# A change to a kernel

A Trainium2 kernel in raw Bass. Each change is traced through the code before it is run; then its result is given, and at the end why.

## The inputs

The reference program's inputs, by name, type and shape:

~~~text
x: float32 [32, 256, 320]
ctx_2048: float32 [32, 77, 512]
L0_xattn_to_q_w: float32 [320, 320]
L0_xattn_to_k_w: float32 [512, 320]
L0_xattn_to_v_w: float32 [512, 320]
L0_xattn_to_k_object_w: float32 [512, 320]
L0_xattn_to_v_object_w: float32 [512, 320]
L0_xattn_to_k_others_w: float32 [512, 320]
L0_xattn_to_v_others_w: float32 [512, 320]
L0_xattn_to_k_ip_w: float32 [512, 320]
L0_xattn_to_v_ip_w: float32 [512, 320]
L0_xattn_to_out_w: float32 [320, 320]
L0_xattn_to_out_b: float32 [320]
L1_xattn_Wq: float32 [320, 320]
L1_xattn_Wk: float32 [320, 512]
L1_xattn_Wv: float32 [320, 512]
L1_xattn_Wk_ip: float32 [320, 512]
L1_xattn_Wv_ip: float32 [320, 512]
L1_xattn_Wo: float32 [320, 320]
L1_xattn_bo: float32 [320]
~~~

## The kernel

This version passes the check below. Parts that the changes do not touch are left out, as marked.

~~~python
from contextlib import ExitStack
import numpy as np
import concourse.bass as bass
from concourse import mybir
F32 = mybir.dt.float32
F32R = mybir.dt.float32r
ALU = mybir.AluOpType
ACT = mybir.ActivationFunctionType
AX = mybir.AxisListType
NB, SQ, C, L, CC = 32, 256, 320, 77, 512
H, D = 20, 16
TOK = NB * SQ
N = 512
NCH = TOK // N
NU = 2 * NCH
# ... lines 16 to 22 left out
XR = 5
# ... lines 24 to 37 left out
def build(nc, a):
    with ExitStack() as ctx:
        def sb(name, shape, dt=F32):
            return ctx.enter_context(nc.sbuf_tensor(name, shape, dt))
        def sem(name):
            return ctx.enter_context(nc.semaphore(name))
# ... lines 44 to 46 left out
        Wv = sb("Wv", [128, 2, 4, C], F32R)
        X32 = sb("X32", [128, XR, 3, N])
# ... lines 49 to 68 left out
        On = sb("On", [128, 3, N])
# ... lines 70 to 77 left out
        Zt = small[96:128, :]
        bias = sb("bias", [128, 2, 3])
        pA = ctx.enter_context(nc.psum_tensor("pA", [128, 4, N], F32))
        pR = ctx.enter_context(nc.psum_tensor("pR", [128, NR, N], F32))
        k_pe, v_pe, q_pe, x_pe, mt_pe, s_pe, pv_pe, o_pe = (
            sem(f"s_{n}_pe") for n in ("k", "v", "q", "x", "mt", "s", "pv", "o"))
        w_hi, x_hi, q_half, k_half, v_half, mt_copied, p_done, o_hi = (
            sem(f"s_{n}") for n in ("w_hi", "x_hi", "q_half", "k_half", "v_half", "mt_copied", "p_done", "o_hi"))
        q_summed, k_summed, r_done, r_last, o_tail, neg_done, zeros = (
            sem(f"s_{n}") for n in ("q_summed", "k_summed", "r_done", "r_last", "o_tail", "neg_done", "zeros"))
# ... lines 88 to 93 stand in the diff
        v_copied = [sem(f"s_v_copied{t}") for t in range(3)]
        q_hi = [[sem(f"s_q_hi{m}_{i}") for i in range(2)] for m in range(3)]
        o_raw = [[sem(f"s_o_raw{k}_{i}") for i in range(2)] for k in range(NG)]
        pads, c_hi, c_lo, x_lo, o_mul, o_lo, nulls = (
            sem(f"s_{n}") for n in ("pads", "c_hi", "c_lo", "x_lo", "o_mul", "o_lo", "nulls"))
        w_lo = {n: sem(f"s_w_lo_{n}") for n in ("Wk", "Wv", "Wq", "Wo")}
        d_mask, d_ident, d_bias, d_neg, d_c = (sem(f"d_{n}") for n in ("mask", "ident", "bias", "neg", "c"))
        d_va = [sem(f"d_va{i}") for i in range(2)]
        d_zg, d_rw, d_rb = (sem(f"d_{n}") for n in ("zg", "rw", "rb"))
        d_on = [sem(f"d_on{r}") for r in range(2)]
        d_zt, d_rwt, d_rbt, d_ont = (sem(f"d_{n}") for n in ("zt", "rwt", "rbt", "ont"))
        d_w = {n: sem(f"d_{n}") for n in ("Wk", "Wv", "Wq", "Wo")}
        d_x = [sem(f"d_x{i}") for i in range(XR)]
        d_y = [sem(f"d_y{i}") for i in range(XR)]
        whole = P[:, :, :, :].rearrange("p a b c -> p (a b c)")
        WROW = {"Wk": 4, "Wv": 4, "Wq": 3, "Wo": 3}
        WAT = {"Wk": 0, "Wv": 4 * C, "Wq": 8 * C}
# ... lines 111 to 120 left out
        def recips(u, part):
            if u >= NU - 3:
                old = Wk[:, :, :].rearrange("p k c -> p (k c)") if u == NU - 3 else Wv[:, :, :, :].rearrange("p s k c -> p (s k c)")
# ... lines 124 to 129 left out
        at = {}
        def mark(kind, *key):
            count[kind] = count.get(kind, 0) + 1
            at[(kind,) + key] = count[kind]
        def all_of(kind, i):
            return max(v for k, v in at.items() if k[0] == kind and k[1] == i)
        def psum(b):
            return pR[:, b, :] if b < NR else pA[:, b - NR, :]
        slot = {}
# ... lines 139 to 142 left out
        def _(pe):
            ring = [None] * (2 * NR)
            four = None
            def take(key, b, *readers):
# ... lines 147 to 150 left out
                slot[key] = b
                return psum(b)
            def take_four(freed, value):
# ... lines 154 to 160 left out
                four = (freed, value)
# ... lines 162 to 194 left out
            def V(w, t, bank):
                if w >= NW:
                    return
                pe.wait_ge(c_lo, w + 1)
                if w % (NW // 2) == 0:
                    weights("Wv", w // (NW // 2))
                mark("V", w, t)
                p = take(("V", w, t), bank, (v_copied[t], w + 1))
                if t == 2:
                    for k in range(4):
                        pe.matmul(p[0:116, 0:C], CS[:, k, 256:372], Wv[:, 0, k, :], start=(k == 0), stop=(k == 3),
                                  skip_group_check=True)
                    for k in range(4):
                        f = pe.matmul(p[0:52, 0:C], CHI[:, k, 256:L4], Wv[:, 1, k, :], start=False, stop=(k == 3),
                                      skip_group_check=True)
                    f.then_inc(v_pe, 1)
                    return
                out = p[0:KT[t], 0:C]
                keys = slice(128 * t, 128 * t + KT[t])
                for k in range(4):
                    for i, (c, s) in enumerate(((0, 0), (0, 1), (1, 0))):
                        f = pe.matmul(out, (CHI, CLO)[c][:, k, keys], Wv[:, s, k, :],
                                      start=(k == 0 and i == 0), stop=(k == 3 and i == 2))
                f.then_inc(v_pe, 1)
# ... lines 219 to 235 left out
            def Q(u, m, bank):
                if u >= NU:
                    return
                first = u == 0 and m == 0
                if first:
                    pe.wait_ge(w_hi, WORDER.index("Wq0") + 1)
                elif u % NCH == 0:
                    weights("Wq", u // NCH)
                mark("Q", u, m)
                p = take(("Q", u, m), bank, (q_lo[m], u + 1) if m < 2 else (q_summed, u + 1))
                if m == 2:
                    pe.wait_ge(x_hi, u + 1)
                    for i, s in enumerate((0, 1, 3, 4, 2)):
                        if s == 3:
                            pe.wait_ge(x_lo, 2 * u + 1)
                        if s == 2:
                            pe.wait_ge(x_lo, 2 * u + 2)
                        f = pe.matmul(p[:, :], Wq[:, s % 3, 256:384], XS[:, s, :], start=(i == 0), stop=(i == 4))
                    f.then_inc(q_pe, 1)
                    return
                pe.wait_ge(x_lo, 2 * u + 2)
                project(p, Wq, XS, m, rounded_first=first).then_inc(q_pe, 1)
            def max_rows(u, bank):
                for part in range(3):
                    pe.wait_ge(x_max[part], NG * u + NG)
                if u == 0:
                    pe.wait_ge(d_ident, 16)
                p = take(("MX", u), bank, (mt_copied, u + 1))
                pe.transpose(p[:, 0:128], Mx[:, 0, :], ident[:, :])
                pe.transpose(p[:, 128:256], Mx[:, 1, :], ident[:, :]).then_inc(mt_pe, 1)
            def run(u, k, n, first, second):
                def take_pair(b, i):
# ... lines 268 to 271 left out
                    slot["X", n, k, i] = b
# ... lines 273 to 353 left out
            def PV_last(k, o_bank=None, z_bank=None):
# ... lines 355 to 364 left out
                for what in ("OL", "ZL"):
                    bank = psum(slot[what, m])
# ... lines 367 to 377 left out
                                          start=first, stop=True, skip_group_check=True)
                f.then_inc(pv_pe, 1)
            def spend(bank, products):
                p = take(("spent",), bank)
                for i in range(products):
                    pe.matmul(p[:, :], Wk[:, 0, 256:384], Wk[:, 1, 0:N], start=True, stop=True)
            def out(u, m, bank):
                if u < 0:
                    spend(bank, 8 if m < 2 else 5)
                    return
                if u % NCH == 0:
                    weights("Wo", u // NCH)
                mark("O", u, m)
                freed = (y_done[m], (1 + (m == 2)) * (u + 1))
                if u == NU - 1:
                    p = take(("O", u, m), bank, freed)
                    ready = {0: (l_hi, 1), 1: (l_hi, 2), 2: (l_tail, 1), 3: (l_lo, 1), 4: (l_lo, 2)} if m == 0 else None
                    project(p, Wo, XS, m, ready).then_inc(o_pe, 1)
                    return
                pe.wait_ge(o_tail, u + 1)
                pe.wait_ge(o_lo, u + 1)
                p = take(("O", u, m), bank, freed)
                project(p, Wo, OS, m).then_inc(o_pe, 1)
            pe.wait_ge(zeros, 1)
            for b in (0, 1, 2, 3, 7):
                pe.matmul(psum(b), OS[:, 0, 0:128].bitcast(F32), OS[:, 0, :].bitcast(F32), start=True, stop=True)
# ... lines 404 to 407 left out
            Q(0, 0, 7)
            Q(0, 1, 4)
            run(None, 0, 0, 0, 2)
            Q(0, 2, 5)
            run(None, 1, 0, 0, 2)
            V(0, 0, 6)
            V(0, 1, 5)
            run(None, 2, 0, 0, 2)
            V(0, 2, 6)
            run(None, 3, 0, 0, 2)
            Q(1, 0, 5)
            run(None, 4, 0, 0, 2)
            Q(1, 2, 6)
            max_rows(0, 3)
            V(1, 0, 1)
            for u in range(NU - 1):
                n, z, w = u + 1, u - 2, u // 2 + 1
                if u % 2 == 0:
                    run(u, 0, n, 2, 0)
                    if u == 0:
                        Q(1, 1, 2)
                        K(w, 0, 3)
                        V(w, 2, 0)
                        run(u, 1, n, 2, 0)
                        spend(3, 4)
                        K(w, 1, 1)
                    elif u < NU - 2:
                        K(w, 0, 3)
                        K(w, 1, 1)
                        Q(u + 1, 1, 2)
                        out(z, 1, 0)
                        run(u, 1, n, 2, 0)
                        out(z, 0, 3)
                        if u < NU - 4:
# ... lines 442 to 453 stand in the diff
                        PV(u, 1, 3)
                        run(u, 4, n, 0, 2)
                        PV(u, 2, 1)
                        max_rows(n, 2)
                        PV(u, 4, 3)
                        PV(u, 3, 0)
                        break
                    run(u, 2, n, 2, 0)
                    if u:
                        out(z, 2, 2)
                    Q(u + 2, 2, 3)
# ... lines 465 to 467 left out
                    Q(u + 2, 0, 2)
                    PV(u, 1, 3)
                    run(u, 4, n, 0, 2)
                    Q(u + 2, 1, 1)
                    V(w, 1, 0)
                    max_rows(n, 2)
# ... lines 474 to 476 left out
                else:
# ... lines 478 to 486 left out
                    if u < NU - 3:
                        Q(u + 2, 2, 0)
                    PV(u, 2, 1)
                    run(u, 4, n, 2, 0)
                    Q(u + 2, 0, 3)
                    PV(u, 3, 2)
                    PV(u, 4, 0)
                    max_rows(n, 3)
                    V(w + 1, 0, 1)
# ... lines 496 to 516 left out
        def _(act):
            def weight_hi(name, l):
                act.wait_ge(d_w[name], 16 * (l + 1))
                if l:
                    act.wait_ge({"Wk": k_pe, "Wv": v_pe, "Wq": q_pe, "Wo": o_pe}[name],
                                max(all_of(name[1].upper(), i) for i in range(NW // 2 if name in ("Wk", "Wv") else NCH)))
# ... lines 523 to 526 left out
                if name == "Wv":
                    act.activation(Wv[:, 0], src, ACT.Copy).then_inc(w_hi, 1)
# ... lines 529 to 532 left out
            def split_x(u):
                if u >= NU:
                    return
                x = u % XR
                act.wait_ge(d_x[x], 32 * (u // XR + 1))
                if u:
                    act.wait_ge(q_pe, all_of("Q", u - 1))
                act.activation(XS[:, 0:3, :], X32[:, x, :, :], ACT.Copy).then_inc(x_hi, 1)
            def K(w, m):
# ... lines 542 to 544 left out
                if m < 2:
                    act.wait_ge(k_pe, at["K", w, m])
# ... lines 547 to 552 left out
                for p in range(2):
                    if m < 2:
                        f = act.activation(KH[:, m, first:first + 2, :, p * L:p * L + L].rearrange("p s b k -> p (s b) k"),
                                           psum(slot["K", w, m])[:, 0:L4].rearrange("p (b k) -> p b k", k=L),
# ... lines 557 to 562 left out
            def k_half_copy(w):
                if w >= NW:
                    return
                act.wait_ge(k_pe, at["K", w, 2])
                if w:
                    act.wait_ge(k_lo[2], w)
                act.activation(Kt[0:64, :], psum(slot["K", w, 2])[64:128, 0:L4], ACT.Copy).then_inc(k_half, 1)
            def Q(u, m):
                if u >= NU:
                    return
                if m < 2:
                    act.wait_ge(q_pe, at["Q", u, m])
                    src, cols = psum(slot["Q", u, m])[:, :], slice(m * N, m * N + N)
                else:
                    act.wait_ge(q_summed, u + 1)
                    src, cols = Qt[:, 0:SQ], slice(2 * N, QC)
                if u > 1:
                    act.wait_ge(s_pe, NG * (u - 2) + (2, 4, 5)[m])
                act.activation(QH[:, u % 2, cols], src, ACT.Copy).then_inc(q_hi[m][u % 2], 1)
            def q_half_copy(u):
                if u >= NU:
                    return
                act.wait_ge(q_pe, at["Q", u, 2])
                if u:
                    act.wait_ge(q_lo[2], u)
                act.activation(Qt[0:64, :], psum(slot["Q", u, 2])[64:128, :], ACT.Copy).then_inc(q_half, 1)
# ... lines 589 to 592 left out
            def V(w, t):
                if w >= NW:
                    return
                act.wait_ge(v_pe, at["V", w, t])
                v_free(w, t)
                act.activation(VS[0:KT[t], t, :], psum(slot["V", w, t])[0:KT[t], 0:C], ACT.Copy).then_inc(v_copied[t], 1)
            def v_half_copy(w):
                if w >= NW:
                    return
                act.wait_ge(v_pe, at["V", w, 2])
                if w:
                    act.wait_ge(v_copied[2], w)
                act.activation(Vt[:, :], psum(slot["V", w, 2])[64:116, 0:C], ACT.Copy).then_inc(v_half, 1)
            def V_last(t):
                act.wait_ge(v_copied[t], NW)
                act.wait_ge(nulls, 1)
                for p in range(2):
                    f = act.activation(VN[0:KT[t], t - 1, p * C:p * C + C].rearrange("p (d h) -> p d h", h=H)[:, :, p:H:2],
                                       VS[0:KT[t], t, :].rearrange("p (d h) -> p d h", h=H)[:, :, p:H:2], ACT.Copy)
                f.then_inc(vn_copied, 1)
            def rounded(m):
# ... lines 614 to 619 stand in the diff
            def S(u, k):
                i = NG * u + k
                act.wait_ge(s_pe, i + 1)
                if i == 0:
                    for name in ("Wk", "Wq", "Wv"):
                        act.wait_ge(w_lo[name], 1)
                if i >= PR:
                    act.wait_ge(pv_pe, at["PV", (i - PR) // NG, (i - PR) % NG])
                act.activation(P[0:L, i % PR, :, :], pA[0:L, :, :], ACT.Exp, scale=float(D) ** -0.5).then_inc(p_done, 1)
            def o_copy(u, k):
                if u < 0:
                    return
                act.wait_ge(pv_pe, at["PV", u, k])
                if u and k < 4:
                    act.wait_ge(d_on[k % 2], 64 * u)
                    act.wait_ge(d_zg, 32 * u)
                elif u:
                    act.wait_ge(d_ont, 64 * u)
                    act.wait_ge(d_zt, 16 * u)
                act.activation(Oraw[:, k, :], psum(slot["PV", u, k])[:, :], ACT.Copy).then_inc(o_raw[k][u % 2], 1)
            def split_o(u, part):
                if u < 0:
                    return
                act.wait_ge(o_mul, 2 * u + part + 1)
                if u >= NU - 3:
                    act.wait_ge(o_pe, all_of("O", u - 1))
                rows, blocks = (slice(0, 128), slice(0, 2)) if part == 0 else (slice(0, 64), slice(2, 3))
                act.activation(OS[rows, blocks, :], On[rows, blocks, :], ACT.Copy).then_inc(o_hi, 1)
            def odd_heads(u):
                for k in (1, 3):
                    act.wait_ge(o_raw[k][u % 2], u // 2 + 1)
                act.wait_ge(o_lo, u)
                for j in range(4):
                    act.dma_start(On[32 * j + D:32 * j + 2 * D, 0:2, :],
# ... lines 654 to 660 left out
            weight_hi("Wv", 0)
            Q(0, 0)
            Q(0, 1)
            q_half_copy(0)
            split_x(1)
            V(0, 0)
            V(0, 1)
            v_half_copy(0)
            Q(1, 0)
            q_half_copy(1)
            max_rows(0)
            weight_hi("Wo", 0)
            for u in range(NU - 1):
                n, v, z, w = u + 1, u - 1, u - 2, u // 2 + 1
                if u % 2 == 0:
                    split_o(z, 0)
                    S(u, 0)
                    split_o(z, 1)
                    if u == 0:
                        Q(1, 1)
                        v_half_copy(w)
                        split_x(2)
                        S(0, 1)
                        K(w, 1)
                    elif u < NU - 2:
                        K(w, 1)
                        Q(u + 1, 1)
                        if u == NCH - 2:
                            weight_hi("Wq", 1)
                        S(u, 1)
                        split_x(u + 2)
                        if u < NU - 4:
# ... lines 693 to 710 stand in the diff
                    k_half_copy(w)
                    o_copy(u, 0)
                    S(u, 3)
                    Q(u + 2, 0)
                    o_copy(u, 1)
                    if u == NCH - 4:
                        weight_hi("Wk", 1)
                    S(u, 4)
                    split_o(v, 0)
                    split_o(v, 1)
                    V(w, 1)
                    max_rows(n)
                else:
                    S(u, 0)
                    split_x(u + 2)
                    if u == NU - 3:
                        V_last(1)
                    S(u, 1)
                    S(u, 2)
                    o_copy(u, 0)
                    S(u, 3)
                    if u < NU - 3:
                        q_half_copy(u + 2)
                    o_copy(u, 2)
                    if u == NCH - 3:
                        weight_hi("Wv", 1)
                    S(u, 4)
# ... lines 738 to 743 stand in the diff
            S(NU - 1, 1)
            odd_heads(NU - 2)
            S(NU - 1, 2)
            S(NU - 1, 3)
# ... lines 748 to 755 stand in the diff
                dve.memset(OS[:, 0, :].bitcast(F32), 0.0).then_inc(zeros, 1)
                dve.wait_ge(c_hi, 1)
                dve.tensor_tensor(CS[:, :, L4 + 12:L4 + 64], C32[:, :, 256:L4], CHI[:, :, 256:L4].bitcast(F32), ALU.subtract)
                dve.tensor_tensor(CLO, C32[:, :, :], CHI.bitcast(F32), ALU.subtract).then_inc(c_lo, 1)
                src = staged("Wk", 0)
                dve.wait_ge(w_hi, 1)
                dve.tensor_tensor(Wk[:, :, C:C + 64], src[:, :, 256:C], Wk[:, :, 256:C].bitcast(F32), ALU.subtract)
                dve.tensor_tensor(Wk[:, :, C + 64:2 * C], src[:, :, 0:256], Wk[:, :, 0:256].bitcast(F32),
                                  ALU.subtract).then_inc(w_lo["Wk"], 1)
            def split_first_x():
                dve.wait_ge(x_hi, 1)
                dve.tensor_tensor(XS[:, 3:5, :], X32[:, 0, 0:2, :], XS[:, 0:2, :].bitcast(F32), ALU.subtract).then_inc(x_lo, 1)
                dve.tensor_tensor(XS[64:128, 2, :], X32[64:128, 0, 2, :], XS[64:128, 2, :].bitcast(F32),
                                  ALU.subtract).then_inc(x_lo, 1)
            def k_parts(w, m, p):
                first = 2 * w % 4
                if m < 2:
                    return (psum(slot["K", w, m])[:, 0:L4].rearrange("p (b k) -> p b k", k=L),
# ... lines 774 to 777 left out
            def K_hi(w, m):
                if w >= NW:
                    return
                if m < 2:
                    dve.wait_ge(k_pe, at["K", w, m])
# ... lines 783 to 801 left out
            def k_sum(w):
                if w >= NW:
                    return
                k = psum(slot["K", w, 2])[:, 0:L4].rearrange("p (s b k) -> p s b k", s=2, b=2)
                t = Kt[:, :].rearrange("p (s b k) -> p s b k", s=2, b=2)
                dve.wait_ge(k_half, w + 1)
                dve.tensor_tensor(t[64:128, :, 0, :], k[0:64, :, 1, :], t[0:64, :, 1, :], ALU.add)
                dve.tensor_tensor(t[0:64, :, 0, :], k[0:64, :, 0, :], t[0:64, :, 0, :], ALU.add).then_inc(k_summed, 1)
            def q_part(u, m):
                cols = slice(m * N, m * N + N) if m < 2 else slice(2 * N, QC)
                return psum(slot["Q", u, m])[:, :] if m < 2 else Qt[:, 0:SQ], QH[:, u % 2, cols], QL[:, u % 2, cols]
            def Q_hi(u, m):
                if u >= NU:
                    return
                q, hi, lo = q_part(u, m)
                if m < 2:
                    dve.wait_ge(q_pe, at["Q", u, m])
                else:
                    dve.wait_ge(q_summed, u + 1)
                if u > 1:
                    dve.wait_ge(s_pe, NG * (u - 2) + (2, 4, 5)[m])
                dve.tensor_copy(hi, q).then_inc(q_hi[m][u % 2], 1)
            def Q_lo(u, m):
                if u >= NU:
                    return
                q, hi, lo = q_part(u, m)
                dve.wait_ge(q_hi[m][u % 2], u // 2 + 1)
                dve.tensor_tensor(lo, q, hi.bitcast(F32), ALU.subtract).then_inc(q_lo[m], 1)
            def q_sum(u):
                if u >= NU:
                    return
                p = psum(slot["Q", u, 2])[:, :]
                dve.wait_ge(q_half, u + 1)
                dve.tensor_tensor(Qt[64:128, 0:SQ], p[0:64, SQ:N], Qt[0:64, SQ:N], ALU.add)
                dve.tensor_tensor(Qt[0:64, 0:SQ], p[0:64, 0:SQ], Qt[0:64, 0:SQ], ALU.add).then_inc(q_summed, 1)
            def V(w, t):
                if w >= NW:
                    return
                dve.wait_ge(v_pe, at["V", w, t])
                if w:
                    for half in ((0,), (0, 1), (1,))[t]:
                        dve.wait_ge(d_va[half], 48 * w)
                v = psum(slot["V", w, t])[0:KT[t], 0:C]
                if t == 2:
                    dve.wait_ge(v_half, w + 1)
                    dve.tensor_tensor(VS[0:KT[t], t, :], v, Vt[:, :], ALU.add).then_inc(v_copied[t], 1)
                    return
                dve.tensor_copy(VS[0:KT[t], t, :], v).then_inc(v_copied[t], 1)
            def X(n, k, part):
# ... lines 851 to 858 left out
                bank = slot["X", n, k, part // 2] + part % 2
# ... lines 860 to 863 left out
            def o_copy(u, k):
                if u < 0:
                    return
                dve.wait_ge(pv_pe, at["PV", u, k])
                if u and k < 4:
                    dve.wait_ge(d_on[k % 2], 64 * u)
                    dve.wait_ge(d_zg, 32 * u)
                elif u:
                    dve.wait_ge(d_ont, 64 * u)
                    dve.wait_ge(d_zt, 16 * u)
                dve.tensor_copy(Oraw[:, k, :], psum(slot["PV", u, k])[:, :]).then_inc(o_raw[k][u % 2], 1)
            def recip(u):
                if u < 0:
                    return
                dve.wait_ge(d_zg, 32 * (u + 1))
                dve.reciprocal(Zg[:, :], Zg[:, :]).then_inc(r_done, 1)
            def recip_last(u):
                if u < 0:
                    return
                dve.wait_ge(d_zt, 16 * (u + 1))
                dve.reciprocal(Zt[:, :], Zt[:, :]).then_inc(r_last, 1)
            def divide_last(m):
                dve.wait_ge(pv_pe, at["PV", NU - 1, min(2 * m + 1, NG - 1)])
                o, z = psum(slot["OL", m])[:, :], psum(slot["ZL", m])[:, :]
# ... lines 888 to 903 left out
            def split_o(u):
                if u < 0:
                    return
                dve.wait_ge(o_hi, 2 * u + 2)
                dve.tensor_tensor(OS[64:128, 2, :], On[0:64, 2, :], OS[0:64, 2, :].bitcast(F32),
                                  ALU.subtract).then_inc(o_tail, 1)
            def out(u, m):
                if u < 0:
                    return
                l, M, x = u // NCH, MT[m], u % XR
                p = psum(slot["O", u, m])
                dve.wait_ge(o_pe, at["O", u, m])
                if u == 0:
                    dve.wait_ge(d_bias, 16)
                dve.scalar_tensor_tensor(out=X32[0:M, x, m, :], in0=p[0:M, :], scalar=bias[0:M, l, m:m + 1],
                                         in1=X32[0:M, x, m, :], op0=ALU.add, op1=ALU.add).then_inc(y_done[m], 1)
                if m == 2:
                    dve.wait_ge(y_done[2], 2 * u + 1)
                    dve.tensor_tensor(X32[0:64, x, 2, :], p[64:128, :], X32[0:64, x, 2, :], ALU.add).then_inc(y_done[2], 1)
# ... lines 923 to 934 left out
            Q_hi(0, 2)
            maxima(0, 2, 0, 1, 2)
            V(0, 2)
            Q_lo(0, 1)
            maxima(0, 3, 0, 1, 2)
            maxima(0, 4, 0, 1, 2)
            Q_lo(0, 0)
            Q_lo(1, 0)
            Q_lo(0, 2)
# ... lines 944 to 946 left out
            Q_hi(1, 2)
            Q_lo(1, 2)
            for u in range(NU - 1):
                n, v, z, w = u + 1, u - 1, u - 2, u // 2 + 1
                if u % 2 == 0:
                    V(w, 0)
                    maxima(n, 0, 1, 0, 2)
                    if u == 0:
                        Q_lo(1, 1)
                        K_hi(w, 0)
                        K_lo(w, 0)
                        V(w, 2)
                        maxima(n, 1, 1, 0, 2)
                        K_lo(0, 2)
                        K_lo(w, 1)
                    elif u < NU - 2:
                        K_hi(w, 0)
                        split_o(z)
                        K_lo(w, 0)
                        K_lo(w, 1)
                        Q_lo(u + 1, 1)
# ... lines 968 to 997 stand in the diff
                    q_sum(u + 2)
                    k_sum(w)
                    maxima(n, 3, 0)
                    K_hi(w, 2)
                    maxima(n, 3, 1)
                    K_lo(w, 2)
                    maxima(n, 3, 2)
                    Q_lo(u + 2, 0)
                    maxima(n, 4, 1, 0)
                    Q_hi(u + 2, 2)
                    maxima(n, 4, 2)
                    Q_lo(u + 2, 2)
                    Q_hi(u + 2, 1)
                    Q_lo(u + 2, 1)
                    split_o(v)
                    o_copy(u, 4)
                    o_copy(u, 2)
                    o_copy(u, 3)
                else:
                    maxima(n, 0, 1, 0, 2)
                    recip_last(v)
                    out(z, 0)
                    maxima(n, 1, 0)
                    recip(v)
# ... lines 1022 to 1024 left out
                    o_copy(u, 1)
# ... lines 1026 to 1030 left out
                    if u < NU - 3:
                        Q_hi(u + 2, 2)
                    maxima(n, 4, 2)
                    if u < NU - 3:
                        Q_lo(u + 2, 2)
                    Q_lo(u + 2, 0)
                    o_copy(u, 3)
            u, v, z = NU - 1, NU - 2, NU - 3
            recip_last(v)
            recip(v)
            out(z, 0)
            out(z, 1)
            out(z, 2)
            divide_last(0)
            split_o(v)
# ... lines 1046 to 1055 stand in the diff
                if w >= NW:
                    return
                pool.wait_ge(d_c, 16 * (w + 1))
                if w:
                    pool.wait_ge(k_pe, all_of("K", w - 1))
                    pool.wait_ge(v_pe, all_of("V", w - 1))
                pool.tensor_copy(CHI, C32[:, :, :]).then_inc(c_hi, 1)
                pool.wait_ge(c_hi, w + 1)
                pool.tensor_tensor(CS[:, :, L4 + 12:L4 + 64], C32[:, :, 256:L4], CHI[:, :, 256:L4].bitcast(F32), ALU.subtract)
                pool.tensor_tensor(CLO, C32[:, :, :], CHI.bitcast(F32), ALU.subtract).then_inc(c_lo, 1)
            def split_x(u):
                if u >= NU:
                    return
                x = u % XR
                pool.wait_ge(x_hi, u + 1)
                pool.tensor_tensor(XS[:, 3:5, :], X32[:, x, 0:2, :], XS[:, 0:2, :].bitcast(F32), ALU.subtract).then_inc(x_lo, 1)
                pool.wait_ge(x_lo, 2 * u + 1)
                pool.tensor_tensor(XS[64:128, 2, :], X32[64:128, x, 2, :], XS[64:128, 2, :].bitcast(F32),
                                   ALU.subtract).then_inc(x_lo, 1)
                pool.wait_ge(x_lo, 2 * u + 2)
            def weight_lo(name, l):
                pool.wait_ge(w_hi, WORDER.index(f"{name}{l}") + 1)
                src = staged(name, l)
                if name == "Wv":
                    pool.tensor_tensor(Wv[:, 1], src, Wv[:, 0].bitcast(F32), ALU.subtract).then_inc(w_lo["Wv"], 1)
# ... lines 1081 to 1090 left out
            def normalise(u, part):
# ... lines 1092 to 1101 left out
                pool.tensor_tensor(On[rows, blocks, :], On[rows, blocks, :], recips(u, part).bitcast(F32),
                                   ALU.mult).then_inc(o_mul, 1)
            def split_o(u):
                if u < 0:
                    return
                pool.wait_ge(o_hi, 2 * u + 1)
                pool.tensor_tensor(OS[:, 3:5, :], On[:, 0:2, :], OS[:, 0:2, :].bitcast(F32), ALU.subtract).then_inc(o_lo, 1)
# ... lines 1109 to 1117 left out
            weight_lo("Wv", 0)
# ... lines 1119 to 1121 left out
            for u in range(NU):
                if u % 2 == 0:
                    split_o(u - 2)
                    if u == NCH - 2:
# ... lines 1126 to 1129 left out
                    split_o(u - 1)
                    if u == NCH - 4:
                        weight_lo("Wk", 1)
                else:
                    split_c(u // 2 + 2)
                    split_x(u + 2)
                    if u == NCH - 3:
                        weight_lo("Wv", 1)
                    normalise(u - 1, 0)
                    normalise(u - 1, 1)
                    if u == NCH + 1:
                        weight_lo("Wo", 1)
                    if u == NCH + 3:
# ... lines 1143 to 1151 stand in the diff
                if l:
                    before = {"Wk": "Wo", "Wv": "Wk", "Wq": "Wv", "Wo": "Wq"}[name]
                    sp.wait_ge(w_lo[before], 1 + (before != "Wo"))
                sp.dma_start(staged(name, l), a[f"{name}{l}"].rearrange("(k p) c -> p k c", p=128)).then_inc(d_w[name], 16)
            def load_x(u):
                if u >= NU:
                    return
                l, c, x = u // NCH, u % NCH, u % XR
                src = a["xT"] if l == 0 else a["y1"]
                if u >= XR:
                    sp.wait_ge(d_y[x], 32 * (u // XR))
                if l:
                    s = u - NCH
                    sp.wait_ge(d_y[s % XR], 32 * (s // XR + 1))
                cols = slice(c * N, c * N + N)
                sp.dma_start(X32[:, x, 0:2, :], src[0:256, cols].rearrange("(k p) n -> p k n", p=128)).then_inc(d_x[x], 16)
                sp.dma_start(X32[:, x, 2, :],
# ... lines 1169 to 1176 left out
            def values(u):
# ... lines 1178 to 1180 left out
                if u == NU - 1:
                    sp.wait_ge(vn_copied, 2)
                    sp.wait_ge(k_pe, max(v for k, v in at.items() if k[0] == "K"))
                    sp.wait_ge(v_pe, max(v for k, v in at.items() if k[0] == "V"))
# ... lines 1185 to 1213 left out
            def natural(u, r):
                if u < 0:
                    return
                if r < 2:
                    for k in (r, r + 2):
                        sp.wait_ge(o_raw[k][u % 2], u // 2 + 1)
                    if u:
                        sp.wait_ge(o_lo, u)
                    for j in range(4):
                        sp.dma_start(On[32 * j + D * r:32 * j + D * r + D, 0:2, :],
                                     Oraw[32 * j:32 * j + D, r:r + 3:2, :]).then_inc(d_on[r], 16)
                    return
                sp.wait_ge(o_raw[4][u % 2], u // 2 + 1)
                if u:
                    sp.wait_ge(o_tail, u)
                for j in range(4):
                    sp.dma_start(On[D * j:D * j + D, 2, :], Oraw[32 * j:32 * j + D, 4, :]).then_inc(d_ont, 16)
# ... lines 1231 to 1239 left out
            def spread(u, part):
                if u < 0:
                    return
                if part == 0:
                    sp.wait_ge(d_rw, 16 * (u + 1))
                    if u >= NU - 3:
                        sp.wait_ge(k_pe if u == NU - 3 else v_pe, all_of("K" if u == NU - 3 else "V", NW - 1))
                    elif u:
                        sp.wait_ge(o_pe, all_of("O", u - 1))
                else:
                    sp.wait_ge(d_rwt, 16 * (u + 1))
                for m in ((0, 1), (2,))[part]:
                    src = a["rd"][u, 8 * m * N:min(8 * m + 8, H) * N].rearrange("(h o c) -> h o c", o=1, c=N)
                    sp.dma_start(recips(u, part)[:, m % 2, :].bitcast(F32),
                                 src.broadcast_to([MT[m] // D, D, N])).then_inc((d_rb, d_rbt)[part], 16)
            def store(u):
                if u < 0:
                    return
                l, c, x = u // NCH, u % NCH, u % XR
                dst = a["y1"] if l == 0 else a["out"]
                cols = slice(c * N, c * N + N)
                for m in range(3):
                    sp.wait_ge(y_done[m], (1 + (m == 2)) * (u + 1))
                sp.dma_start(dst[0:256, cols].rearrange("(k p) n -> p k n", p=128), X32[:, x, 0:2, :]).then_inc(d_y[x], 16)
                sp.dma_start(dst[256:C, cols], X32[0:64, x, 2, :]).then_inc(d_y[x], 16)
            load_c(0)
            sp.dma_start(mask[:, :], a["mask"]).then_inc(d_mask, 16)
            weight_load("Wk", 0)
            load_x(0)
            weight_load("Wq", 0)
            sp.wait_ge(d_x[0], 32)
            weight_load("Wv", 0)
            load_x(1)
            load_c(1)
            sp.dma_start(ident[:, :], a["ident"]).then_inc(d_ident, 16)
            sp.dma_start(neg_raw[:, :], a["neg"]).then_inc(d_neg, 16)
            sp.dma_start(bias[:, :, :].rearrange("p a b -> p (a b)"), a["bias"]).then_inc(d_bias, 16)
            weight_load("Wo", 0)
            values(0)
            for u in range(NU):
                v, z = u - 1, u - 2
                if u % 2 == 0:
                    sums(v, 2)
                    load_x(u + 2)
                    if u == NU - 2:
                        sums(v, 1)
                        natural(v, 0)
                        put_recips(v, 1)
                        put_recips(v, 0)
                        natural(v, 1)
                        spread(v, 0)
                        spread(v, 1)
                        natural(v, 2)
# ... lines 1293 to 1295 left out
                        continue
                    values(u + 1)
                    sums(v, 1)
                    for r in range(3):
                        natural(v, r)
# ... lines 1301 to 1307 left out
                    load_x(u + 3)
                else:
                    sums(v, 2)
                    sums(v, 1)
                    if u == NU - 1:
                        natural(v, 0)
                        put_recips(v, 1)
                        put_recips(v, 0)
                        spread(v, 0)
                        spread(v, 1)
# ... lines 1318 to 1329 stand in the diff
                    store(z)
                    sums(u, 0)
                    if u == NCH - 7:
                        weight_load("Wk", 1)
                    if u == NCH - 3:
                        weight_load("Wq", 1)
                    if u == NCH - 1:
                        weight_load("Wo", 1)
            store(NU - 2)
            u = NU - 1
            cols = slice((NCH - 1) * N, NCH * N)
            for m in (0, 2, 1):
                sp.wait_ge(y_done[m], (1 + (m == 2)) * (u + 1))
                sp.dma_start(a["out"][128 * m:128 * m + MT[m], cols], X32[0:MT[m], u % XR, m, :]).then_inc(d_y[u % XR], 16)
            for x in range(XR):
                sp.wait_ge(d_y[x], 32 * len(range(x, NU, XR)) + 16 * (x == u % XR))
def kernel(**inputs):
    import concourse.bacc as _bacc
    from concourse.bass_utils import run_bass_kernel_spmd as _run
    x = np.asarray(inputs["x"])
    ctx = np.asarray(inputs["ctx_2048"])
    def dup(w):
        w = np.concatenate([w, w[256:320]], axis=0)
        return np.ascontiguousarray(np.concatenate([w[:, 256:320], w[:, 0:256]], axis=1))
    def by_d(w):
        return np.ascontiguousarray(w.reshape(CC, H, D).transpose(0, 2, 1).reshape(CC, C))
# ... lines 1356 to 1361 left out
    arrays = {
# ... lines 1363 to 1372 left out
        "bias": np.concatenate([column(w["L0_xattn_to_out_b"]), column(w["L1_xattn_bo"])], axis=1),
# ... lines 1374 to 1386 left out
~~~

## The check

Each version is built for the chip and then run in the instruction-level simulator with its race detector on. The run must end, and the outputs must be finite and agree with the reference within bounds. A version can fail by a data race, a semaphore race, a deadlock, NaN or inf, wrong values, a read of memory that it has not written, or a refusal by the build. The simulator fills memory that was never written with NaN and refuses most reads of bytes that still belong to an earlier tile. The race detector takes semaphore waits and drains, with what follows from them, as order. Queue order serves between TensorE's matmuls and transposes, except in the row-tile case below; on another engine it does not order a compute instruction's write after an earlier compute instruction's read, whatever the distance. It also counts as data races, when nothing orders them, two engines on one PSUM bank and 32-partition quadrant, reads included; two matmuls from different row tiles of one tiling mode into one bank and quadrant; and two Pool instructions in which different Q7 cores both read or both write the same 16 partitions, the cores being counted from each operand's start partition. A wait on an engine's compute instruction covers its earlier compute instructions. Most reads of SBUF or PSUM bytes last written under another tensor's name are refused, padding included.

## Change 1, to the kernel above

~~~diff
--- before.py
+++ after.py
@@ -88,6 +88,7 @@
         x_max = [sem(f"s_x_max{i}") for i in range(3)]
         q_lo = [sem(f"s_q_lo{m}") for m in range(3)]
         y_done = [sem(f"s_y_done{m}") for m in range(3)]
+        biased = sem("s_biased")
         vn_copied, l_div, l_raw, l_hi, l_tail, l_lo = (sem(f"s_{n}") for n in ("vn_copied", "l_div", "l_raw", "l_hi", "l_tail", "l_lo"))
         k_hi = [sem(f"s_k_hi{m}") for m in range(3)]
         k_lo = [sem(f"s_k_lo{m}") for m in range(3)]
@@ -442,12 +443,12 @@
                             V(w, 2, 0)
                     else:
                         Q(u + 1, 1, 2)
+                        V(w - 1, 2, 1)
                         out(z, 1, 0)
                         run(u, 1, n, 2, 0)
                         out(z, 0, 3)
-                        V(w - 1, 2, 0)
                         run(u, 2, n, 2, 0)
-                        Q(u + 1, 2, 3)
+                        Q(u + 1, 2, 0)
                         PV(u, 0, 1)
                         run(u, 3, n, 2, 0)
                         out(z, 2, 2)
@@ -614,6 +615,12 @@
                 act.wait_ge(l_raw, m + 1)
                 rows = slice(0, MT[m])
                 act.activation(XS[rows, m, :], last_o(m)[rows, :], ACT.Copy).then_inc(l_hi, 1)
+            def with_bias(u, m):
+                act.wait_ge(o_pe, at["O", u, m])
+                act.wait_ge(o_tail, u + 1)
+                act.wait_ge(o_lo, u + 1)
+                act.activation(On[:, m, :], psum(slot["O", u, m])[:, :], ACT.Identity,
+                               bias=bias[:, u // NCH, m:m + 1]).then_inc(biased, 1)
             def max_rows(u):
                 act.wait_ge(mt_pe, u + 1)
                 act.activation(Mt[:, :], psum(slot["MX", u])[:, 0:256], ACT.Copy).then_inc(mt_copied, 1)
@@ -693,18 +700,18 @@
                             v_half_copy(w)
                     else:
                         Q(u + 1, 1)
+                        v_half_copy(w - 1)
                         S(u, 1)
-                        v_half_copy(w - 1)
                         S(u, 2)
-                        V_last(2)
                         q_half_copy(u + 1)
                         o_copy(u, 0)
                         S(u, 3)
-                        split_o(v, 0)
+                        V_last(2)
                         o_copy(u, 1)
                         S(u, 4)
+                        split_o(v, 0)
+                        max_rows(n)
                         split_o(v, 1)
-                        max_rows(n)
                         break
                     S(u, 2)
                     q_half_copy(u + 2)
@@ -738,6 +745,10 @@
                     Q(u + 2, 0)
                     if u == NCH + 1:
                         weight_hi("Wo", 1)
+                    if u == NU - 3:
+                        max_rows(n)
+                        o_copy(u, 4)
+                        continue
                     o_copy(u, 4)
                     max_rows(n)
             S(NU - 1, 0)
@@ -748,8 +759,11 @@
             split_o(NU - 2, 0)
             split_o(NU - 2, 1)
             S(NU - 1, 4)
-            for m in range(3):
-                rounded(m)
+            rounded(0)
+            with_bias(NU - 2, 0)
+            rounded(1)
+            rounded(2)
+            with_bias(NU - 2, 1)
         @block.vector
         def _(dve):
             def split_first():
@@ -968,30 +982,30 @@
                         out(z, 1)
                         maxima(n, 1, 1, 0, 2)
                         recip_last(v)
+                        out(z, 0)
                         recip(v)
-                        out(z, 0)
                         if u < NU - 4:
                             V(w, 2)
                     else:
                         split_o(z)
                         Q_lo(u + 1, 1)
-                        recip_last(v)
-                        recip(v)
+                        V(w - 1, 2)
                         out(z, 1)
                         maxima(n, 1, 1, 0, 2)
                         out(z, 0)
-                        V(w - 1, 2)
+                        recip_last(v)
+                        recip(v)
                         maxima(n, 2, 0, 1, 2)
                         q_sum(u + 1)
+                        Q_hi(u + 1, 2)
                         maxima(n, 3, 0, 1, 2)
-                        Q_hi(u + 1, 2)
-                        Q_lo(u + 1, 2)
                         out(z, 2)
                         maxima(n, 4, 1, 0, 2)
                         o_copy(u, 2)
                         o_copy(u, 4)
                         o_copy(u, 3)
                         split_o(v)
+                        Q_lo(u + 1, 2)
                         break
                     maxima(n, 2, 0, 1, 2)
                     out(z, 2)
@@ -1046,10 +1060,10 @@
             divide_last(1)
             divide_last(2)
             tail_last()
-            for u in (v, NU - 1):
-                out(u, 0)
-                out(u, 2)
-                out(u, 1)
+            out(v, 2)
+            out(NU - 1, 0)
+            out(NU - 1, 2)
+            out(NU - 1, 1)
         @block.gpsimd
         def _(pool):
             def split_c(w):
@@ -1143,9 +1157,12 @@
                         pool.wait_ge(w_lo["Wo"], 2)
                         pool.memset(stage[:, :, :], 0.0).then_inc(nulls, 1)
             split_o(NU - 2)
+            u, x = NU - 2, (NU - 2) % XR
             for m in range(2):
                 pool.wait_ge(l_hi, m + 1)
                 pool.tensor_tensor(XS[:, 3 + m, :], last_o(m), XS[:, m, :].bitcast(F32), ALU.subtract).then_inc(l_lo, 1)
+                pool.wait_ge(biased, m + 1)
+                pool.tensor_tensor(X32[:, x, m, :], On[:, m, :], X32[:, x, m, :], ALU.add).then_inc(y_done[m], 1)
         @block.sync
         def _(sp):
             def weight_load(name, l):
@@ -1318,12 +1335,13 @@
                         natural(v, 2)
                         store(z)
                         break
-                    for r in range(3):
-                        natural(v, r)
+                    natural(v, 1)
+                    natural(v, 0)
+                    if u == NCH - 3:
+                        weight_load("Wv", 1)
+                    natural(v, 2)
                     put_recips(v, 0)
                     put_recips(v, 1)
-                    if u == NCH - 3:
-                        weight_load("Wv", 1)
                     values(u + 1)
                     spread(v, 0)
                     spread(v, 1)
~~~

### Trace

1. Hunks in order.
- New semaphore `biased`.
- PE, u=30 (NU=32): `V(15,2)` moves from bank 0 to bank 1, right after `Q(31,1,2)`. `Q(31,2)` moves from bank 3 to bank 0.
- ACT: new `with_bias` reads an O bank and `bias`, and writes `On[:, m, :]`.
- ACT, u=30: `v_half_copy`, `V_last(2)`, `split_o(29)` and `max_rows(31)` are reordered.
- ACT, u=29: `max_rows(30)` goes before `o_copy(29,4)`.
- ACT tail: `with_bias(30,0)` follows `rounded(0)`, and `with_bias(30,1)` follows `rounded(2)`.
- DVE: the `recip` calls move, and `V`, `Q_hi` and `Q_lo` are reordered at u=30. The tail drops `out(30,0)` and `out(30,1)`.
- Pool tail: two adds into `X32[:, 0, m, :]`, each incrementing `y_done[m]`.
- SP, odd u: `natural` order becomes 1, 0, 2, and `weight_load("Wv",1)` is earlier.

2. PE at u=30. Does moving V(15,2) make a cycle? PE order is Q(31,1), V(15,2), O(28,1), run 1. ACT order is `Q(u + 1, 1)`, `v_half_copy(w - 1)`, `S(u, 1)`. DVE order is Q_lo(31,1), V(15,2), out(28,1), maxima 1. The three agree. `v_half_copy(15)` waits `v_copied[2]` >= 15, set by window 14. DVE V(15,2) waits `d_va[1]` >= 720, the value V(15,1) waited for at u=28. V(15,2) records `(v_copied[t], w + 1)`, so 16, as bank 1's release. No cycle.

3. Q(31,2) in bank 0. Its release is `q_summed` >= 32. DVE runs `q_sum(u + 1)` after maxima 2 and before maxima 3, where run 3 uses bank 0 again for part 2. ACT makes `q_half_copy(31)` after S(30,2), before S(30,3). The consumers follow PE's order.

4. Q_lo(31,2) is now after maxima 4 and `split_o(v)`. Would X(31,4) need the low part and hang? At the start, `maxima(0, 4, 0, 1, 2)` precedes `Q_lo(0, 2)`, so the maxima need only the high part. `Q_hi(31,2)` has moved earlier; its wait is `s_pe` >= 150, the scores of u=29. DVE `split_o(29)` waits `o_hi` >= 60, which ACT gives after `max_rows(31)`; those need DVE maxima 4 only, which stand earlier on DVE. This closes.

5. ACT `max_rows(30)` before `o_copy(29,4)`: PE issues `PV(u, 4, 0)` and then `max_rows(n, 3)`. Bank 3's transposes do not ask for the copy of bank 0. `V_last(2)` later at u=30 waits `v_copied[2]` >= 16 and `nulls`; both are independent of S(30,3). Fine.

6. DVE recips: at u=30 they come after `out(z, 0)`, which needs only unit 28's projections. SP: natural parts 0 and 1 write different rows, `32 * j + D * r`, and count on separate `d_on[r]`. `weight_load("Wv", 1)` at u=13 waits `w_lo["Wk"]` >= 2, from Pool at u=12, which needs no transfer of SP's u=13 still to come. No cycle here.

7. `with_bias` operands. PSUM is legal for ACT, and the bias is a [128,1] SBUF scalar. Does ACT read `bias` before its load is ordered? It waits `o_tail` >= 31 from DVE, whose earlier `out(0,0)` waited `d_bias`, 16. That closes it.

8. `On[:, m, :]` overwritten: its last readers for unit 30 are ACT `split_o(30,0)` and Pool `split_o(30)`. `o_lo` >= 31 is Pool's 31st split (units 0 to 30), and Pool itself waited `o_hi` >= 61. Both reads are ordered before the write. Pool reads On after `wait_ge(biased, m + 1)`, so GpSimd never touches PSUM, which the Trainium skill's PSUM page forbids. Where `last_o` lives is left out.

9. Deadlock in the tail? `with_bias(30,0)` waits O(30,0), which needs the splits of unit 30, already issued by ACT. Pool's l_lo 2 waits biased 1. O(31,0) waits l_lo 2. PE's own tail order is left out; nothing printed closes a circle.

10. `y_done[0]`. Unit 30's increment is now Pool's, unit 31's is DVE's. `store(NU - 2)` waits `y_done[0]` >= 31. Can DVE's increment meet it early? O(31,0) is `ready` only at `(l_lo, 2)`. Pool's l_lo 2 comes after the m=0 add, and a wait on an engine's compute instruction covers its earlier compute instructions. DVE `out(31,0)` waits that O. Hence Pool's increment is first.

11. `y_done[1]`. Pool order: l_lo 2, then `wait_ge(biased, 2)`, then the add with `then_inc(y_done[1], 1)`. The l_lo 2 wait therefore does not cover this add. O(31,1) is called with `ready` None (`if m == 0 else None`). DVE `out(31,1)` waits `o_pe` at O(31,1) only, then increments `y_done[1]`. `biased` 2 needs ACT after `rounded(2)`, and O(31,0) asks for `l_hi` 1 and 2, `l_tail`, `l_lo`, none of which contains `with_bias(30,1)`. DVE's `out(30,2)`, `out(31,0)` and `out(31,2)` add no wait for it.

12. The counter stands at 30 after `out(29,1)`. SP's `store(30)` waits `sp.wait_ge(y_done[m], (1 + (m == 2)) * (u + 1))`, so 31 for m=1. Either Pool's increment for unit 30 or DVE's for unit 31 can raise 30 to 31. Should DVE be first, SP would store `X32[:, 0, 1, :]` while Pool still has to add to it. Formerly both increments came from DVE's one queue, unit 30 first; the removed loop took that order away.

13. Could a bank release close it? If O(31,1) takes O(30,1)'s bank, PE waits `y_done[1]` >= 31 before the matmul, and DVE's increment would follow Pool's. The tail's bank numbers are in left-out lines. No printed line gives that order.

14. Other tail accesses: Pool's X32 add touches blocks 0 and 1 of slot 0, DVE `out(30,2)` block 2, unit 31 slot 1. They are disjoint. SP's final waits at 32 need both increments and are safe.

15. Weighing: the reorderings at u=29 and u=30 close, and so does the reuse of On. What stays open is `y_done[1]` at 31, fed by two engines without a printed order. The forecast is a semaphore race on that wait, with a pass possible if the unseen bank choice orders O(31,1) behind it.

Verdict before the run: it fails with a semaphore race (chance of passing: 36 in 100).

### Result

The version failed with a semaphore race.

~~~text
SemaphoreRace: DVE (I-17099) increments semaphore 130:s_y_done1 from 31 to 32 and is not ordered after SP (I-19437)'s wait for it >= 31, which can be met by Pool (I-17678) (incremented it to 31) and also by this update: on hardware the wait may pass after either.
~~~

## Trying a fix

Steps 11 and 12 found it: SP's wait for 31 is `store(NU - 2)`, Pool's 31 is its m=1 add for unit 30, and DVE's 32 is `out(NU - 1, 1)`. DVE needs a wait for Pool's increment before its own; step 10 already orders `y_done[0]`.

~~~diff
--- before.py
+++ after.py
@@ -1064,4 +1064,5 @@
             out(NU - 1, 0)
             out(NU - 1, 2)
+            dve.wait_ge(y_done[1], NU - 1)
             out(NU - 1, 1)
         @block.gpsimd
~~~

DVE leaves `y_done[1]` at 30 after unit 29, so its wait for 31 needs Pool's add. Its increment to 32 then follows the one SP counted. Pool's add needs ACT's second `biased`, whose printed DVE inputs precede the new wait, so a deadlock is unlikely. The remaining risk is a hidden fault in the left-out tail, such as the place of `last_o` or a bank release. Chance of passing: 83 in 100.

The patched version passed the check.

The run confirms that the added wait clears the report and uncovers no second fault in the check; the patched version was not run on a chip. It cures the race: DVE's last increment now follows Pool's. Given up is the overlap of Pool's add for block 1 with DVE's `out(NU - 1, 1)`. The moves at u=29 and u=30 passed only together with the rest, so no run proves each of them alone.

## Why change 1 failed

An increment that a `>=` wait did not count is safe when it is ordered after that wait, or after the increments that the wait counted. The message names the first order as missing. It also says that DVE's own update can meet the wait, so the second was missing too; the printed lines give no such order, but PE's tail banks are left out of them.

In the kernel before change 1, `for u in (v, NU - 1)` kept both increments on DVE, unit 30 first.

On a chip, were DVE's increment first, SP could store `X32[:, 0, 1, :]` before Pool adds to it. That order is not run.

The trace in hindsight. Steps 11 and 12 decided it. The result settles step 13's doubt: whatever the tail banks are, no bank release ordered DVE's increment behind Pool's in the failing version. Step 10's contrast fits as well: the patched version adds no wait for `y_done[0]` and passes. Step 2's remark on ACT's V(15,1) rests on `v_free`, step 4's on the maxima rests partly on the left-out body of `X`, and step 9 said that PE's tail order is not printed. Step 4 leaves out that ACT's `split_o(29, 1)`, which gives `o_hi` 60, also waits for `o_mul` >= 60 from Pool and for unit 28's projections; the passing run shows that these close no circle either.

To carry over. When one of several increments of a counter moves to another engine, check for each `>=` wait that every increment it does not count is ordered after the wait or after the increments that it counts. A wait on an earlier instruction of the new engine covers nothing issued after it.
